# A change to a kernel

A Trainium2 kernel in Tile. Each change is traced through the code before it is run; then its result is given, and at the end why.

## The inputs

From the reference program:

~~~python
kernel_name = 'mk_decoder_preln_d4_seqx_r4_38baa7'
~~~

The reference program's inputs, by name, type and shape:

~~~text
x: float32 [16, 128, 256]
ctx_768: float32 [16, 128, 192]
L0_attn_Wq: float32 [256, 256]
L0_attn_bq: float32 [256]
L0_attn_Wk: float32 [256, 256]
L0_attn_bk: float32 [256]
L0_attn_Wv: float32 [256, 256]
L0_attn_bv: float32 [256]
L0_attn_Wo: float32 [256, 256]
L0_attn_bo: float32 [256]
L0_xattn_Wq: float32 [256, 256]
L0_xattn_bq: float32 [256]
L0_xattn_Wk: float32 [192, 256]
L0_xattn_bk: float32 [256]
L0_xattn_Wv: float32 [192, 256]
L0_xattn_bv: float32 [256]
L0_xattn_Wo: float32 [256, 256]
L0_xattn_bo: float32 [256]
L0_xattn_ln_gamma: float32 [256]
L0_xattn_ln_beta: float32 [256]
L0_ffn_Wr: float32 [256, 32]
L0_ffn_br: float32 [32]
L0_ffn_Wg_s: float32 [256, 128]
L0_ffn_bg_s: float32 [128]
L0_ffn_Wu_s: float32 [256, 128]
L0_ffn_bu_s: float32 [128]
L0_ffn_Wd_s: float32 [128, 256]
L0_ffn_bd_s: float32 [256]
L0_ffn_Wg: float32 [32, 256, 128]
L0_ffn_bg: float32 [32, 128]
L0_ffn_Wu: float32 [32, 256, 128]
L0_ffn_bu: float32 [32, 128]
L0_ffn_Wd: float32 [32, 128, 256]
L0_ffn_bd: float32 [32, 256]
L1_attn_W_q: float32 [256, 256]
L1_attn_W_k: float32 [256, 256]
L1_attn_W_v: float32 [256, 256]
L1_attn_W_o: float32 [256, 256]
L1_attn_centers: float32 [16, 64, 16]
L1_attn_log_scales: float32 [16, 64]
L1_attn_amplitudes: float32 [16, 64]
L1_xattn_Wq: float32 [256, 1024]
L1_xattn_Wk: float32 [192, 1024]
L1_xattn_Wv: float32 [192, 1024]
L1_xattn_Wo: float32 [1024, 256]
L1_xattn_bo: float32 [256]
L1_ffn_w_gate: float32 [1024, 256]
L1_ffn_w_up: float32 [1024, 256]
L1_ffn_w_down: float32 [256, 1024]
L2_attn_norm_w: float32 [256]
L2_attn_out_w_blk: float32 [256, 512]
L2_attn_out_b_blk: float32 [256]
L2_attn_f_in_w: float32 [1288, 256]
L2_attn_f_conv_w: float32 [768, 4]
L2_attn_f_conv_b: float32 [768]
L2_attn_f_dt_bias: float32 [8]
L2_attn_f_A_log: float32 [8]
L2_attn_f_D: float32 [8]
L2_attn_f_gnorm_w: float32 [512]
L2_attn_f_out_w: float32 [256, 512]
L2_attn_b_in_w: float32 [1288, 256]
L2_attn_b_conv_w: float32 [768, 4]
L2_attn_b_conv_b: float32 [768]
L2_attn_b_dt_bias: float32 [8]
L2_attn_b_A_log: float32 [8]
L2_attn_b_D: float32 [8]
L2_attn_b_gnorm_w: float32 [512]
L2_attn_b_out_w: float32 [256, 512]
L2_xattn_Wq: float32 [256, 512]
L2_xattn_Wk: float32 [192, 512]
L2_xattn_Wv: float32 [192, 512]
L2_xattn_Wout: float32 [512, 256]
L2_xattn_bout: float32 [256]
L2_ffn_Wg: float32 [256, 8]
L2_ffn_W1: float32 [8, 256, 512]
L2_ffn_W2: float32 [8, 512, 256]
L3_attn_proj_w: float32 [256, 256]
L3_attn_proj_b: float32 [256]
L3_attn_wq: float32 [16, 16, 16]
L3_attn_wk: float32 [16, 16, 16]
L3_xattn_Wq: float32 [256, 512]
L3_xattn_Wk: float32 [192, 512]
L3_xattn_Wv: float32 [192, 512]
L3_xattn_Wo: float32 [512, 256]
L3_xattn_bo: float32 [256]
L3_ffn_W_fc: float32 [1024, 256]
L3_ffn_b_fc: float32 [1024]
L3_ffn_A_fc: float32 [16, 256]
L3_ffn_B_fc: float32 [1024, 16]
L3_ffn_W_proj: float32 [256, 1024]
L3_ffn_b_proj: float32 [256]
L3_ffn_A_proj: float32 [16, 1024]
L3_ffn_B_proj: float32 [256, 16]
~~~

## The kernel

This version passes the check below. Parts that the changes do not touch are left out, as marked.

~~~python
from contextlib import ExitStack
import concourse.bass as bass
import concourse.tile as tile
from concourse import bass_isa, mybir
from concourse.masks import make_identity
from concourse._compat import with_exitstack
F = mybir.dt.float32
BF = mybir.dt.bfloat16
U32 = mybir.dt.uint32
AF = mybir.ActivationFunctionType
ALU = mybir.AluOpType
AX = mybir.AxisListType
PSUM = bass.MemoryType.PSUM
P = 128
B = 16
T = B * P
DM = 256
DC = 192
NG = 4
GB = B // NG
GT = GB * P
EPS = 1e-5
MAGIC = 12582912.0
NEG = -1.0e30
class Decoder:
# ... lines 26 to 31 left out
        self.hp = pool("hidden", 1)
# ... lines 33 to 42 left out
        self.col = const.tile([P, a["cols"].shape[1]], F, tag="cols", name="cols")
        nc.sync.dma_start(out=self.col, in_=a["cols"])
        self.ident = const.tile([P, P], F, tag="ident", name="ident")
        make_identity(nc, self.ident)
        self.identb = const.tile([P, P], BF, tag="identb", name="identb")
        nc.vector.tensor_copy(self.identb, self.ident)
        self.ones = const.tile([P, P], F, tag="ones", name="ones")
# ... lines 50 to 52 left out
        self.tri = {}
        for name, step, mult in (("up", 1, -1), ("low", -1, 1)):
# ... lines 55 to 74 left out
        self.ps = self.psum.enter_context(self.tc.tile_pool(name="psum", bufs=1, space=PSUM))
    def close_psum(self):
        self.psum.close()
    def b1(self, name="b1"):
        return self.ps.tile([P, 512], F, tag="b1", name=name, bufs=4)
    def b2(self, name="b2"):
        return self.ps.tile([P, 1024], F, tag="b2", name=name, bufs=2)
    def small(self, shape, name, dt=F, bufs=None):
        return self.sm.tile(shape, dt, tag=f"{name}_{'x'.join(map(str, shape))}", name=name, bufs=bufs)
# ... lines 84 to 90 left out
        return self.wp.tile(shape, F, tag="w8", name=name, bufs=7)
    def load_into(self, dst, key):
        src = self.a[key]
# ... lines 94 to 108 left out
    def row(self, key):
        r = self.wp.tile([1, DM], F, tag="row", name=key, bufs=6)
        self.nc.sync.dma_start(out=r, in_=self.a[key])
        return r
    def brow(self, wk, key):
        r = wk.tile([P, DM], F, tag=key, name=key)
        self.nc.sync.dma_start(out=r, in_=self.a[key].to_broadcast([P, DM]))
        return r
    def c(self, name):
        lo, n = COLS[name]
        return self.col[:, lo : lo + n]
    def b(self, name):
        lo, n = BCAST[name]
        return self.bc[:, lo : lo + n]
    def mm(self, out, pairs, bias=None):
        n = len(pairs)
        for i, (lhsT, rhs) in enumerate(pairs):
            self.nc.tensor.matmul(out, lhsT, rhs, start=i == 0, stop=i == n - 1 and bias is None)
        if bias is not None:
            self.nc.tensor.matmul(out, self.ones[0:1, 0 : out.shape[0]], bias, start=False, stop=True)
# ... lines 129 to 132 left out
    def transpose_group(self, src, dst, width=DM, shift=None):
# ... lines 134 to 141 left out
    def rsqrt(self, out, in_, scale=1.0):
        self.nc.scalar.activation(out, in_, AF.Sqrt, bias=self.eps[:, 0:1], scale=scale)
        self.nc.vector.reciprocal(out, out)
    def norm_tokens(self, src, dst, engine=None):
        nc = self.nc
        st = self.small([P, GB, 6], "bnst")
        mv = self.small([P, GB, 2], "bnmv")
        rs = self.small([P, GB], "rstd")
# ... lines 150 to 157 left out
    def layernorm(self, g, engine=None):
        h = self.hp.tile([P, GB, DM], F, tag="h", name="h", bufs=2)
        self.norm_tokens(self.x[g], h, engine)
        return h
    def hidden_T(self, h, shift=None):
        hT = self.hp.tile([P, 2, GT], F, tag="hT", name="hT", bufs=5)
        self.transpose_group(h, hT, shift=shift)
        return hT
    def add_x(self, g, t, ps):
        self.nc.vector.tensor_tensor(self.x[g][:, t, :], self.x[g][:, t, :], ps, ALU.add)
    def project_out(self, wk, c, wo, bias, done):
        nch = c.shape[1] // P
        cT = wk.tile([P, nch, P], F, tag="cT", name="cT", bufs=2)
        for k0 in range(0, nch, 4):
            k1 = min(nch, k0 + 4)
            ps = self.b1("ctr")
            for k in range(k0, k1):
                self.nc.tensor.transpose(ps[:, (k - k0) * P : (k - k0 + 1) * P], c[:, k * P : (k + 1) * P], self.ident)
            self.evac(cT[:, k0:k1, :].rearrange("p c n -> p (c n)"), ps[:, 0 : (k1 - k0) * P])
        po = self.b1("proj")[:, 0:DM]
        self.mm(po, [(cT[:, k, :], wo[:, k, :]) for k in range(nch)], bias)
        done(po)
# ... lines 180 to 188 left out
    def pinned(self, *a, **k):
        self.tc.keep_in_program_order(self.nc.tensor.matmul(*a, **k))
    def pinned_transpose(self, out, in_):
        self.tc.keep_in_program_order(self.nc.tensor.transpose(out, in_, self.ident))
# ... lines 193 to 197 left out
        ps = self.b1("v")[:, 0:DM]
# ... lines 199 to 206 left out
        tiles = [self.b1("s16") for _ in range(4)]
        for ps in tiles:
# ... lines 209 to 225 left out
        tiles = [self.b2("st16").rearrange("p (r h a q) -> p r h a q", r=2, h=2, a=2) for _ in range(2)]
# ... lines 227 to 251 left out
        for i, st in enumerate(tiles):
# ... lines 253 to 265 left out
        ps = self.b1("o16")
# ... lines 267 to 279 left out
        ps = self.b1("o16t")
# ... lines 281 to 290 left out
        ps = self.b1("ctr")[:, 0:DM]
# ... lines 292 to 296 left out
        ps = self.b1("proj")[:, 0:DM]
# ... lines 298 to 336 left out
    def l0_attn(self):
# ... lines 338 to 342 left out
        with self.tc.tile_pool(name="l0a", bufs=1) as wk:
# ... lines 344 to 359 left out
            def prologue(g):
                hT = self.hidden_T(self.layernorm(g))
# ... lines 362 to 366 left out
                for half in range(2):
                    cols = slice(half * P, (half + 1) * P)
# ... lines 369 to 391 left out
    def l0_xattn(self):
# ... lines 393 to 400 left out
        with self.tc.tile_pool(name="l0x", bufs=1) as wk:
            bq, bv, bo = (self.brow(wk, f"L0_xattn_{n}") for n in ("bq", "bv", "bo"))
            def prologue(g):
                kT = wk.tile([P, 2, GT], F, tag="kT", name="kT", bufs=2)
                sq = self.hp.tile([P, 2, GT], F, tag="hT", name="ksq", bufs=5)
# ... lines 406 to 420 left out
                hT = self.hidden_T(self.layernorm(g))
                qp = wk.tile([P, GB, DM], F, tag="qp", name="qp", bufs=2)
                n = self.small([P, GB], "l2n")
                junk = wk.tile([P, DM], BF, tag="junk", name="junk", bufs=1)
# ... lines 425 to 459 left out
    def l0_ffn(self):
# ... lines 461 to 477 left out
        with self.tc.tile_pool(name="l0f", bufs=1) as wk:
            hTs = []
            w_all = wk.tile([P, B * E + P], F, tag="w_all", name="w_all")
            nc.gpsimd.memset(w_all[:, B * E :], 0.0)
            for g in range(NG):
                hT = self.hidden_T(self.layernorm(g))
# ... lines 484 to 520 left out
            for e in range(-1, E):
# ... lines 522 to 524 left out
                for g in range(NG):
# ... lines 526 to 537 left out
                    for t in range(GB):
                        o = (g * GB + t) * E + e
                        xt = self.x[g][:, t, :]
                        nc.vector.scalar_tensor_tensor(xt, pd[:, t, :], w_all[:, o : o + 1], xt, ALU.mult, ALU.add)
    def l1_attn(self):
        nc = self.nc
        wq, wk_, wv, wo = self.load4(["L1_attn_W_q", "L1_attn_W_k", "L1_attn_W_v", "L1_attn_W_o"])
        cb = self.slot([P, 2, 512], "centers")
        nc.sync.dma_start(out=cb.rearrange("p a n -> p (a n)"), in_=self.a["L1_centers"])
        ob = self.slot([P, 2, 512], "log_scales")
        obf = ob.rearrange("p a n -> p (a n)")
        nc.sync.dma_start(out=obf, in_=self.a["L1_log_scales"].to_broadcast([P, 1024]))
        S = lambda t: slice(t * P, (t + 1) * P)
        R = lambda j: slice(32 * j, 32 * j + 32)
        with self.tc.tile_pool(name="l1a", bufs=1) as wk:
# ... lines 553 to 579 left out
            def prologue(g):
                hT = self.hidden_T(self.layernorm(g))
                res = []
                for name, w in (("kT", wk_), ("qT", wq)):
                    if name == "kT":
                        dst, d2 = (wk.tile([P, 2, GT], F, tag=n, name=n, bufs=2) for n in ("kT", "kT2"))
                    else:
                        dst, d2 = (self.hp.tile([P, 2, GT], F, tag="hT", name=n, bufs=5) for n in ("qT", "qT2"))
# ... lines 588 to 603 left out
            def queries(s, p):
                qT, qT2 = s[0][2:]
                cols = slice(p * 256, p * 256 + 256)
                tiles = [self.b2("yq").rearrange("p (r h n) -> p r h n", r=2, h=2) for _ in range(2)]
# ... lines 608 to 627 left out
            def keys(s, t):
                kT, kT2 = s[0][:2]
                tiles = [self.b2("yk").rearrange("p (r n) -> p r n", r=2) for _ in range(2)]
# ... lines 631 to 655 left out
            def combine(g, t, v, ka, qa):
# ... lines 657 to 671 left out
                tiles = [self.b1("num")[:, 0:256] for _ in range(2)]
                cols = slice((t % 2) * P, (t % 2) * P + P)
# ... lines 674 to 724 left out
    def xattn64(self, H, names, bias, tag):
# ... lines 726 to 730 left out
        R = lambda j: slice(64 * j, 64 * j + 64)
        S = lambda t: slice(t * P, (t + 1) * P)
        units = [(g, n, t) for g in range(NG) for n in range(H // 8) for t in range(GB)]
        with self.tc.tile_pool(name=tag, bufs=1) as wk:
            bo = self.brow(wk, bias)
            hTs = {}
            def prologue(g, n):
# ... lines 738 to 740 left out
                kb = self.hp.tile([P, 4, GT], BF, tag="hT", name="kb", bufs=5)
                qb = wk.tile([P, 4, GT], BF, tag="qb", name="qb", bufs=1)
                v = [wk.tile([P, 8, 64], F, tag="v64", name="v64", bufs=6) for _ in range(GB)]
                def both(tiles, full, part):
                    for ps, (l, r) in zip(tiles, full):
                        nc.tensor.matmul(ps, l, r, start=True, stop=False)
                    for ps, (l, r) in zip(tiles, part):
                        nc.tensor.matmul(ps, l, r, start=False, stop=True)
                for i in range(0, 4, 2):
                    tiles = [self.b1("kT") for _ in range(2)]
                    cols = [slice((4 * n + i + j) * P, (4 * n + i + j + 1) * P) for j in range(2)]
# ... lines 752 to 767 left out
                for t in range(0, GB, 2):
                    tiles = [self.b1("v64") for _ in range(2)]
                    tok = [slice(g * GT + (t + j) * P, g * GT + (t + j + 1) * P) for j in range(2)]
                    cols = slice(n * 512, (n + 1) * 512)
# ... lines 772 to 787 left out
            def scores(s, t):
                st = self.b2("st64").rearrange("p (j i q) -> p j i q", j=2, i=4)
# ... lines 790 to 817 left out
            def sums(e):
                ps = self.b1("d64")[:, 0:P]
                for j in range(2):
                    for i in range(4):
                        self.pinned(ps[32 * i : 32 * i + 32, :], pick[:, j, :], e[:, j, i, :], start=j == 0, stop=j == 1)
                r = wk.tile([P, P], F, tag="r64", name="r64", bufs=2)
                nc.vector.reciprocal(r, ps)
                return r
# ... lines 826 to 839 left out
            def project(g, n, t, cT):
                ps = self.b1("proj")[:, 0:DM]
                for i in range(4):
                    self.pinned(ps, cT[:, S(i)], wo[:, 4 * n + i, :], start=i == 0, stop=i == 3)
                self.add_x(g, t, ps)
# ... lines 845 to 848 left out
            for m in range(N + 2):
                if 0 < m <= N:
                    r = sums(es[m - 1])
                if m < N:
                    t = units[m][2]
                    st = scores(state[m // GB], t)
# ... lines 855 to 861 left out
                if m > 1:
                    project(*units[m - 2], cTs.pop(m - 2))
# ... lines 864 to 867 left out
    def quantized(self, src, out, unit, engine):
        nc = self.nc
        nt = src.shape[1]
        nc.vector.tensor_reduce(unit, src, AX.X, ALU.max, apply_absolute_value=True)
        nc.vector.tensor_scalar(unit, unit, 1e-5, 1.0 / 127.0, ALU.max, ALU.mult)
        q = self.small([P, nt], "qscale")
        nc.vector.reciprocal(q, unit)
        for t in range(nt):
            engine.tensor_scalar(out[:, t, :], src[:, t, :], q[:, t : t + 1], MAGIC, ALU.mult, ALU.add)
    def l1_ffn(self):
        nc = self.nc
        ws = [self.load(f"L1_ffn_{n}") for n in ("w_gate", "w_up", "w_down")]
        with self.tc.tile_pool(name="l1f", bufs=1) as wk:
# ... lines 881 to 885 left out
            for i, w in enumerate(ws):
                flat = w.rearrange("p c n -> p (c n)")
                p16 = self.small([P, 16], "p16")
                nc.vector.tensor_reduce(
                    p16, flat.rearrange("p (a n) -> p a n", a=16), AX.X, ALU.add, apply_absolute_value=True
                )
                nc.vector.tensor_reduce(part[:, i : i + 1], p16, AX.X, ALU.add)
            ps = self.b1("wsum")[:, 0:3]
            self.mm(ps, [(self.ones, part)])
            nc.vector.tensor_scalar(mean, ps, 1.0 / (1024 * DM), 1e-5, ALU.mult, ALU.max)
            nc.vector.reciprocal(wsc, mean)
            wb = []
            for i, w in enumerate(ws):
# ... lines 899 to 901 left out
                t = wk.tile(list(w.shape), BF, tag=f"wb{i}", name=f"wb{i}")
                nc.vector.tensor_scalar(t.rearrange("p c n -> p (c n)"), flat, -MAGIC, None, ALU.add)
                wb.append(t)
            wg, wu, wd = wb
            for g in range(NG):
                h = self.layernorm(g, nc.gpsimd)
                ds = self.small([P, GB], "ds")
                self.quantized(h, h, ds, nc.gpsimd)
                hT = wk.tile([P, 2, GT], BF, tag="hTb", name="hTb", bufs=2)
                self.transpose_group(h, hT, shift=-MAGIC)
                sg = self.small([P, 2, GB], "sg")
                for i in range(2):
                    nc.vector.tensor_scalar(sg[:, i, :], ds, mean[:, i : i + 1], None, ALU.mult)
                for t in range(GB):
                    y = wk.tile([P, 1, 1024], F, tag="gy", name="gy", bufs=3)
                    for n in range(2):
                        o = slice(n * 512, (n + 1) * 512)
                        ps = self.b2("gu")
                        for i, w in enumerate((wg, wu)):
                            self.mm(
                                ps[:, i * 512 : (i + 1) * 512], [(hT[:, k, t * P : (t + 1) * P], w[:, k, o]) for k in range(2)]
                            )
                        nc.scalar.activation(y[:, 0, o], ps[:, 0:512], AF.Silu, scale=sg[:, 0, t : t + 1])
                        up = wk.tile([P, 512], F, tag="up", name="up", bufs=2)
                        nc.scalar.activation(up, ps[:, 512:1024], AF.Copy, scale=sg[:, 1, t : t + 1])
                        nc.gpsimd.tensor_tensor(y[:, 0, o], y[:, 0, o], up, ALU.mult)
                    dy = self.small([P, 1], "dy")
                    self.quantized(y, y, dy, nc.vector)
                    nc.gpsimd.tensor_scalar(dy, dy, mean[:, 2:3], None, ALU.mult)
                    yT = wk.tile([P, 8, P], BF, tag="yT", name="yT", bufs=2)
                    for n in range(2):
                        ps = self.b1("ytr")
                        for k in range(4):
                            o = (4 * n + k) * P
                            nc.tensor.transpose(ps[:, k * P : (k + 1) * P], y[:, 0, o : o + P], self.ident)
                        nc.scalar.activation(
                            yT[:, 4 * n : 4 * n + 4, :].rearrange("p c n -> p (c n)"), ps, AF.Identity, bias=shift
                        )
                    po = self.b1("down")[:, 0:DM]
                    self.mm(po, [(yT[:, k, :], wd[:, k, :]) for k in range(8)])
                    xt = self.x[g][:, t, :]
                    nc.vector.scalar_tensor_tensor(xt, po, dy[:, 0:1], xt, ALU.mult, ALU.add)
    def l2_attn(self):
        nc = self.nc
        CH, NH = 768, 8
        dirs = ("f", "b")
        wz, wx, pw = {}, {}, {}
        for d in dirs:
            wz[d] = self.load(f"L2_{d}_wz")
            wx[d] = self.load(f"L2_{d}_wx")
        ow = self.slot([P, 2, 2, 512], "out_w")
# ... lines 953 to 959 stand in the diff
                    for k in range(2):
                        nc.vector.tensor_scalar(w[:, k, :], w[:, k, :], self.c("L2_norm_w")[:, k : k + 1], None, ALU.mult)
            pw = wk.tile([P, 2, 4, DM], F, tag="pw", name="pw")
            for i, d in enumerate(dirs):
                for c in range(4):
                    ps = self.b1("pw")[:, 0:DM]
                    self.mm(ps, [(ow[:, i, k, c * P : (c + 1) * P], wb[:, 2 * i + k, :]) for k in range(2)])
                    nc.vector.tensor_scalar(pw[:, i, c, :], ps, self.c(f"L2_{d}_gnorm")[:, c : c + 1], None, ALU.mult)
            na = wk.tile([P, 2, NH], F, tag="na", name="na")
# ... lines 969 to 1091 stand in the diff
        nc = self.nc
        E, CAP = 8, T // 8
        NB = B + E - 1
        I32 = mybir.dt.int32
        wg = self.wp.tile([P, 2, E], F, tag="wg2", name="wg2")
        self.load_into(wg, "L2_ffn_Wg")
        hs = self.tc.dram_tile([NB * P, DM], F, name="hs")
        ys = self.tc.dram_tile([NB * P, DM], F, name="ys")
        with self.tc.tile_pool(name="l2f", bufs=1) as wk:
            tile_ = lambda shape, name, dt=F, bufs=1: wk.tile(shape, dt, tag=name, name=name, bufs=bufs)
            zero = tile_([P, DM], "zero")
            nc.gpsimd.memset(zero, 0.0)
            for b in range(NB):
                nc.sync.dma_start(out=hs[b * P : (b + 1) * P, :], in_=zero)
            onesb = tile_([P, P], "onesb", BF)
            nc.gpsimd.memset(onesb, 1.0)
            upb = tile_([P, P], "upb", BF)
            nc.gpsimd.tensor_copy(upb, self.tri["up"])
            bits = tile_([P, 15, 3, E], "bits", I32)
            for i in range(15):
# ... lines 1112 to 1120 left out
            run = [tile_([P, 8 + B, E], f"run{i}", BF) for i in range(2)]
# ... lines 1122 to 1128 left out
            for g in range(NG):
                hg = h[:, g * GB : (g + 1) * GB, :]
                self.norm_tokens(self.x[g], hg)
                hT = self.hidden_T(hg)
                for t in range(GB):
                    o = (g * GB + t) * E
                    self.mm(logits[:, o : o + E], [(hT[:, k, t * P : (t + 1) * P], wg[:, k, :]) for k in range(2)])
            p3 = tile_([P, B, E], "p3")
            flat = lambda a: a.rearrange("p t e -> p (t e)")
            m = self.small([P, B], "m16")
            l3 = logits.rearrange("p (t e) -> p t e", e=E)
            nc.vector.tensor_reduce(m, l3, AX.X, ALU.max)
            bcast = lambda a: a.unsqueeze(2).to_broadcast([P, B, E])
            over_t = lambda a: a.unsqueeze(1).to_broadcast([P, B, E])
            nc.vector.tensor_tensor(p3, l3, bcast(m), ALU.subtract)
            nc.scalar.activation(flat(p3), flat(p3), AF.Exp)
            nc.vector.tensor_reduce(m, p3, AX.X, ALU.add)
            nc.vector.reciprocal(m, m)
            nc.vector.tensor_tensor(p3, p3, bcast(m), ALU.mult)
# ... lines 1148 to 1150 left out
            mask = tile_([P, 3, B, E], "mask", BF)
            count = tile_([P, 3, E], "count")
            step = tile_([P, E], "step", I32)
            for i in range(14, -1, -1):
                nc.vector.tensor_tensor(
                    cand, bits[:, i], thr.unsqueeze(1).to_broadcast([P, 3, E]), ALU.bitwise_or
                )
                nc.vector.tensor_tensor(
                    mask,
                    p3.unsqueeze(1).to_broadcast([P, 3, B, E]),
                    cand.bitcast(F).unsqueeze(2).to_broadcast([P, 3, B, E]),
# ... lines 1162 to 1164 left out
                self.mm(ps, [(onesb, mask.rearrange("p j t e -> p (j t e)"))])
                nc.vector.tensor_reduce(count, ps.rearrange("p (j t e) -> p j e t", j=3, e=E), AX.X, ALU.add)
                nc.vector.tensor_scalar(count, count, CAP - 0.5, float(1 << (2 * i)), ALU.is_ge, ALU.mult)
                with nc.allow_low_precision(reason="whole numbers of two bits"):
                    nc.vector.tensor_reduce(step, count.rearrange("p j e -> p e j"), AX.X, ALU.add)
                nc.vector.tensor_tensor(thr, thr, step, ALU.bitwise_or)
            thrf = over_t(thr.bitcast(F))
            def ranks(mask):
                nc.vector.tensor_copy(run[0][:, 8:, :], mask)
                for i, k in enumerate((1, 2, 4, 8)):
                    src, dst = run[i % 2], run[1 - i % 2]
                    nc.vector.tensor_tensor(dst[:, 8:, :], src[:, 8:, :], src[:, 8 - k : 8 + B - k, :], ALU.add)
                ps = self.b1("rank")
                self.mm(ps[:, 0 : B * E], [(upb, flat(mask)), (onesb, flat(run[0][:, 7 : 7 + B, :]))])
                self.mm(ps[:, B * E : (B + 1) * E], [(onesb, run[0][:, 7 + B, :])])
                return ps[:, 0 : B * E].rearrange("p (t e) -> p t e", e=E), ps[:, B * E : (B + 1) * E]
            above = tile_([P, B, E], "above", BF)
            equal = tile_([P, B, E], "equal", BF)
            nc.vector.tensor_tensor(above, p3, thrf, ALU.is_gt)
            nc.vector.tensor_tensor(equal, p3, thrf, ALU.is_equal)
            _, n = ranks(above)
            rest = self.small([P, E], "rest8")
            nc.vector.tensor_scalar(rest, n, -1.0, float(CAP), ALU.mult, ALU.add)
            rank, _ = ranks(equal)
# ... lines 1189 to 1214 left out
            for i, k in enumerate((1, 2, 4)):
                src, dst = ends[i % 2], ends[1 - i % 2]
# ... lines 1217 to 1246 left out
            hbs, hTs, ws, yTs = {}, {}, {}, {}
# ... lines 1248 to 1265 left out
            def tokens(b):
# ... lines 1267 to 1269 left out
                hTs[b] = wk.tile([P, 2, P], F, tag="hTs", name="hTs", bufs=3)
                nc.vector.tensor_copy(hTs[b].rearrange("p c n -> p (c n)"), ps)
            def first_product(b):
                ps = self.b1("h1")
                hT = hTs.pop(b)
# ... lines 1275 to 1305 left out
            for t in range(B):
# ... lines 1307 to 1310 left out
                xt = self.x[t // GB][:, t % GB, :]
                nc.vector.scalar_tensor_tensor(xt, back, gate[:, t : t + 1], xt, ALU.mult, ALU.add)
    def l3_attn(self):
        nc = self.nc
        pw = self.load("L3_proj_wT")
# ... lines 1316 to 1319 left out
        with self.tc.tile_pool(name="l3a", bufs=1) as wk:
# ... lines 1321 to 1335 left out
            for g in range(NG):
                hT = self.hidden_T(self.layernorm(g))
# ... lines 1338 to 1348 left out
            with self.tc.tile_pool(name="l3ps", bufs=1, space=PSUM) as pp:
                self.l3_units(wk, pp, wqk, pT, v, slot1, mts)
            self.open_psum()
    def l3_units(self, wk, pp, wqk, pT, v, slot1, mts):
# ... lines 1353 to 1356 left out
        def pinned(*a, **k):
            self.tc.keep_in_program_order(nc.tensor.matmul(*a, **k))
        def project(hg):
            half, o = hg // 2, (hg % 2) * P
            qT, kT = (self.slot([P, T], n) for n in ("qT", "kT"))
            qb, kb = (self.hp.tile([P, T], BF, tag="hT", name=n, bufs=5) for n in ("qb", "kb"))
            heads[hg] = qT, kT, qb, kb
            for g in range(NG):
                gs = slice(g * GT, (g + 1) * GT)
                ps = [one(n) for n in ("q", "k")]
                for i in range(2):
                    self.mm(ps[i], [(wqk[:, i, half, o : o + P], pT[half][:, gs])])
                nc.scalar.copy(qT[:, gs], ps[0])
                nc.scalar.activation(kT[:, gs], ps[1], AF.Identity, bias=slot1)
                nc.gpsimd.tensor_copy(qb[:, gs], qT[:, gs])
                nc.gpsimd.tensor_copy(kb[:, gs], kT[:, gs])
# ... lines 1373 to 1410 left out
        def finish(u, sb):
# ... lines 1412 to 1416 left out
            rs = self.small([P, GB, 4], "rsum")
# ... lines 1418 to 1422 left out
            xt = self.x[g][:, :, hg * 64 : (hg + 1) * 64]
            nc.gpsimd.tensor_tensor(xt, xt, c, ALU.add)
        mxs = maxima()
        for _ in range(32 + 8):
            next(mxs, None)
        before, done = None, None
# ... lines 1429 to 1435 left out
        for u in range(16):
# ... lines 1437 to 1439 left out
            for kt in range(B):
                ks = slice(kt * P, (kt + 1) * P)
                e = wk.tile([P, 4, GT], F, tag="e", name="e", bufs=3)
                for jj in (1, 0):
                    next(mxs, None)
                    ps = pp.tile([P, 2, GT], F, tag="st", name="st", bufs=2)
                    for i in range(2):
                        j = 2 * jj + i
                        pinned(ps[:, i, :], kT[r(j), ks], qT[r(j), gs], start=True, stop=True)
                    nc.scalar.activation(e[:, 2 * jj : 2 * jj + 2, :], ps, AF.Exp, scale=1.0 / 16.0)
# ... lines 1450 to 1454 left out
                if kt == 0:
                    acc = None
                if acc is None:
                    acc = pp.tile([P, GT], F, tag="acc", name="acc", bufs=1)
                before = u, kt, e, acc
# ... lines 1460 to 1462 left out
    def l3_ffn(self):
        nc = self.nc
        ws = [self.load("L3_W_fcT"), self.load("L3_W_projT")]
        bp = self.row("L3_ffn_b_proj")
        outv = self.out.rearrange("(g b s) d -> g s b d", b=GB, s=P)
        with self.tc.tile_pool(name="l3f", bufs=1) as wk:
# ... lines 1469 to 1473 left out
            for i, w in enumerate(ws):
                nc.vector.tensor_reduce(
                    mx[:, i : i + 1], w.rearrange("p c n -> p (c n)"), AX.X, ALU.max, apply_absolute_value=True
# ... lines 1477 to 1481 left out
            nc.vector.reciprocal(inv, sc)
            for i, (w, a, b) in enumerate(((ws[0], "A_fc", "BT_fc"), (ws[1], "A_proj", "BT_proj"))):
# ... lines 1484 to 1489 left out
                for c in range(w.shape[1]):
                    for o in range(0, width, step):
                        ps = self.b1("lora")[:, 0:step]
                        self.mm(ps, [(lora[a][:, c * P : (c + 1) * P], lora[b][:, o : o + step])])
                        wt = w[:, c, o : o + step]
                        nc.vector.scalar_tensor_tensor(wt, ps, 2.0, wt, ALU.mult, ALU.add)
            wf, wp = ws
            for g in range(NG):
                hT = self.hidden_T(self.layernorm(g))
                y = wk.tile([P, 8, GT], F, tag="y", name="y", bufs=2)
                for c in range(8):
                    ps = self.b1("fc")
                    self.mm(ps, [(wf[:, k, c * P : (c + 1) * P], hT[:, k, :]) for k in range(2)])
                    nc.scalar.activation(y[:, c, :], ps, AF.Gelu, bias=self.c("L3_b_fc")[:, c : c + 1])
                for t in range(GB):
                    po = self.b1("pr")[:, 0:DM]
                    self.mm(po, [(y[:, c, t * P : (t + 1) * P], wp[:, c, :]) for c in range(8)], bp)
                    self.add_x(g, t, po)
                nc.sync.dma_start(out=outv[g], in_=self.x[g])
LAYERS = [
    f"l{n}_{part}" for n in range(4) for part in ("attn", "xattn", "ffn")
]
@with_exitstack
def kernel_body(ctx: ExitStack, tc: tile.TileContext, a: dict, out: bass.AP):
# ... lines 1514 to 1516 left out
    d.close_psum()
COLS = {}
BCAST = {}
def _layout(inputs):
    import numpy as np
    i = {k: np.asarray(v) for k, v in inputs.items()}
    col = lambda v: v.reshape(-1, P).T
    conv = lambda w: w.reshape(6, P, 4).transpose(1, 0, 2).reshape(P, 24)
    cols = {
        "L0_attn_bq": col(i["L0_attn_bq"]),
        "L0_attn_bk": col(i["L0_attn_bk"]),
        "L0_xattn_bk": col(i["L0_xattn_bk"]),
        "L0_bg_s": col(i["L0_ffn_bg_s"]),
        "L0_bu_s": col(i["L0_ffn_bu_s"]),
        "L0_bg": i["L0_ffn_bg"].T,
        "L0_bu": i["L0_ffn_bu"].T,
        "L2_norm_w": col(i["L2_attn_norm_w"]),
        "L3_proj_b": col(i["L3_attn_proj_b"]),
        "L3_b_fc": col(i["L3_ffn_b_fc"]),
    }
# ... lines 1537 to 1542 stand in the diff
        "ln_gamma": i["L0_xattn_ln_gamma"],
        "ln_beta": i["L0_xattn_ln_beta"],
# ... lines 1545 to 1551 stand in the diff
        for name, v in parts.items():
            table[name] = (lo, v.shape[axis])
            lo += v.shape[axis]
    a = {
        "x": i["x"].reshape(T, DM),
        "ctxT": i["ctx_768"].reshape(T, DC).T,
        "cols": np.concatenate(list(cols.values()), 1),
        "bcast": np.concatenate(list(bcast.values()))[None],
    }
    for n in ("L0_attn_W", "L0_xattn_W"):
        for k in "qkvo":
            a[n + k] = i[n + k]
    for n in ("L0_attn_bv", "L0_attn_bo", "L0_xattn_bq", "L0_xattn_bv", "L0_xattn_bo", "L0_ffn_bd_s",
              "L1_xattn_bo", "L2_attn_out_b_blk", "L2_xattn_bout", "L3_attn_proj_b", "L3_xattn_bo", "L3_ffn_b_proj"):
        a[n] = i[n][None]
    for n in ("Wr", "Wg_s", "Wu_s", "Wd_s", "Wg", "Wu", "Wd", "bd"):
        a[f"L0_ffn_{n}"] = i[f"L0_ffn_{n}"]
    turned = lambda v: np.swapaxes(v.reshape(2, 4, 2, -1), 1, 2)
    a["L1_attn_W_q"], a["L1_attn_W_k"] = i["L1_attn_W_q"], i["L1_attn_W_k"]
    a["L1_attn_W_v"] = turned(i["L1_attn_W_v"].T).reshape(DM, DM).T
    a["L1_attn_W_o"] = turned(i["L1_attn_W_o"]).reshape(DM, DM)
    a["L1_amp"] = turned(i["L1_attn_amplitudes"]).reshape(4, 4, 64).swapaxes(0, 1).reshape(4, 256)
    cen = np.zeros((8, 16, 2, 8, 64), np.float32)
# ... lines 1575 to 1584 left out
    for d in "fb":
        wT = i[f"L2_attn_{d}_in_w"].T
        a[f"L2_{d}_wz"], a[f"L2_{d}_wx"] = wT[:, 0:512], wT[:, 512:]
    a["L2_wbT"] = i["L2_attn_out_w_blk"].T
    a["L3_proj_wT"] = i["L3_attn_proj_w"].T
    for n in ("wq", "wk"):
        w = np.zeros((2, 8, 16, 8, 32), np.float32)
# ... lines 1592 to 1596 left out
    for n in ("fc", "proj"):
        a[f"L3_A_{n}"] = i[f"L3_ffn_A_{n}"]
        a[f"L3_BT_{n}"] = i[f"L3_ffn_B_{n}"].T
    return {k: np.ascontiguousarray(v) for k, v in a.items()}
def kernel(**inputs):
# ... lines 1602 to 1605 left out
    for name, v in _layout(inputs).items():
        arrays[f"in_{name}_dram"] = v
        aps[name] = nc.dram_tensor(f"in_{name}_dram", v.shape, mybir.dt.from_np(v.dtype), kind="ExternalInput").ap()
    out = nc.dram_tensor("out_0_dram", (T, DM), F, kind="ExternalOutput").ap()
# ... lines 1610 to 1613 left out
~~~

## The check

Each version is built for the chip and then run in the instruction-level simulator with its race detector on. The run must end, and the outputs must be finite and agree with the reference within bounds. A version can fail by a data race, a semaphore race, a deadlock, NaN or inf, wrong values, a read of memory that it has not written, or a refusal by the build. The simulator fills memory that was never written with NaN and refuses most reads of bytes that still belong to an earlier tile. Tile gives a tile its slot at its first write; tiles of one tag take their slots in the order in which the code first writes them, while other ready work may be reordered; a deadlock over slots is found when the kernel is built.

## Change 1, to the kernel above

~~~diff
--- before.py
+++ after.py
@@ -953,7 +953,8 @@
         for i, d in enumerate(dirs):
             self.load_into(ow[:, i], f"L2_attn_{d}_out_w")
         wb = self.load("L2_wbT")
-        ob = self.row("L2_attn_out_b_blk")
+        S = lambda t: slice(t * P, (t + 1) * P)
+        R = lambda j: slice(32 * j, 32 * j + 32)
         with self.tc.tile_pool(name="l2a", bufs=1) as wk:
             for d in dirs:
                 for w in (wz[d], wx[d]):
@@ -969,123 +970,236 @@
             nc.scalar.activation(na.rearrange("p a h -> p (a h)"), self.b("L2_A_log"), AF.Exp)
             nc.vector.tensor_scalar(na, na, -1.0, None, ALU.mult)
             upto = {"f": self.tri["up"], "b": self.tri["low"]}
-            after = {}
-            for d, t in (("f", "low"), ("b", "up")):
-                after[d] = wk.tile([P, P], F, tag=f"after_{d}", name=f"after_{d}")
-                nc.vector.tensor_tensor(after[d], self.tri[t], self.ident, ALU.subtract)
+            m32 = wk.tile([P, 32], F, tag="m32", name="m32")
+            nc.vector.tensor_reduce(m32, self.ident.rearrange("p (t n) -> p n t", t=4), AX.X, ALU.add)
+            kind = wk.tile([P, 2], F, tag="kind", name="kind")
+            nc.vector.tensor_reduce(kind, m32[:, 0:16].rearrange("p (k n) -> p k n", k=2), AX.X, ALU.add)
+            each = wk.tile([P, NH], F, tag="each", name="each")
+            nc.vector.tensor_tensor(each, m32[:, 0:8], m32[:, 8:16], ALU.add)
+            never = {}
+            for d in dirs:
+                never[d] = wk.tile([P, P], BF, tag=f"never_{d}", name=f"never_{d}")
+                nc.vector.tensor_scalar(never[d], upto[d], -NEG, NEG, ALU.mult, ALU.add)
+            da = self.hp.tile([P, 2, B, 32], F, tag="hT", name="da", bufs=5)
+            nc.gpsimd.memset(da, 0.0)
+            obr = self.brow(wk, "L2_attn_out_b_blk")
+            hTs = []
+            ps = self.b1("dt")[:, 0 : 2 * B * NH]
             for g in range(NG):
-                h = self.layernorm(g)
+                h = self.hp.tile([P, GB, DM], F, tag="h", name="h", bufs=2)
+                st = self.small([P, GB, 6], "bnst")
+                mv = self.small([P, GB, 2], "bnmv")
+                rs = self.small([P, GB], "rstd")
+                for t in range(GB):
+                    nc.vector.bn_stats(st[:, t, :], self.x[g][:, t, :])
+                    nc.vector.bn_aggr(mv[:, t, :], st[:, t, :])
+                self.rsqrt(rs, mv[:, :, 1])
+                for t in range(GB):
+                    nc.vector.tensor_scalar(
+                        h[:, t, :], self.x[g][:, t, :], mv[:, t, 0:1], rs[:, t : t + 1], ALU.subtract, ALU.mult
+                    )
+                ss = self.small([P, GB], "ss")
+                nc.vector.tensor_tensor(ss, mv[:, :, 1], rs, ALU.mult)
+                nc.vector.tensor_tensor(ss, ss, rs, ALU.mult)
+                self.rsqrt(ss, ss)
                 nc.gpsimd.tensor_tensor(self.x[g], self.x[g], h, ALU.add)
-                ss = self.small([P, GB], "ss")
-                junk = wk.tile([P, DM], F, tag="junk", name="junk", bufs=2)
-                for t in range(GB):
-                    nc.scalar.activation(junk, h[:, t, :], AF.Square, accum_out=ss[:, t : t + 1])
-                self.rsqrt(ss, ss, 1.0 / DM)
-                for t in range(GB):
-                    nc.vector.tensor_scalar(h[:, t, :], h[:, t, :], ss[:, t : t + 1], None, ALU.mult)
-                hT = self.hidden_T(h)
-                ps = self.b1("dt")[:, 0 : 2 * GB * NH]
+                nc.gpsimd.tensor_tensor(self.x[g], self.x[g], obr.unsqueeze(1).to_broadcast([P, GB, DM]), ALU.add)
+                for t in range(GB):
+                    nc.scalar.activation(h[:, t, :], h[:, t, :], AF.Copy, scale=ss[:, t : t + 1])
+                hTs.append(self.hidden_T(h))
                 for i, d in enumerate(dirs):
                     for t in range(GB):
-                        o = (i * GB + t) * NH
+                        o = (i * B + g * GB + t) * NH
                         self.mm(
-                            ps[:, o : o + NH], [(hT[:, k, t * P : (t + 1) * P], wx[d][:, k, CH : CH + NH]) for k in range(2)]
+                            ps[:, o : o + NH], [(hTs[g][:, k, S(t)], wx[d][:, k, CH : CH + NH]) for k in range(2)]
                         )
-                dt = wk.tile([P, 2, GB, NH], F, tag="dt", name="dt", bufs=2)
-                da = wk.tile([P, 2, GB, NH], F, tag="da", name="da", bufs=2)
-                e = self.small([P, 2 * GB * NH], "dte")
-                u = self.small([P, 2 * GB * NH], "dtu")
-                v = self.small([P, 2 * GB * NH], "dtv")
-                dtf = dt.rearrange("p a t h -> p (a t h)")
-                for i in range(2):
-                    o = slice(i * GB * NH, (i + 1) * GB * NH)
+            dt = wk.tile([P, 2, B, NH], F, tag="dt", name="dt")
+            e, u, v = (wk.tile([P, 2 * B * NH], F, tag=n, name=n, bufs=2) for n in ("sq", "sq", "cbm"))
+            dtf = dt.rearrange("p a t h -> p (a t h)")
+            for i in range(2):
+                nc.vector.tensor_tensor(
+                    dt[:, i],
+                    ps[:, i * B * NH : (i + 1) * B * NH].rearrange("p (t h) -> p t h", t=B),
+                    self.b("L2_dt_bias")[:, i * NH : (i + 1) * NH].unsqueeze(1).to_broadcast([P, B, NH]),
+                    ALU.add,
+                )
+            nc.scalar.activation(e, dtf, AF.Abs)
+            nc.scalar.activation(e, e, AF.Exp, scale=-1.0)
+            nc.vector.tensor_scalar(u, e, 1.0, None, ALU.add)
+            nc.vector.scalar_tensor_tensor(e, u, -1.0, e, ALU.add, ALU.subtract)
+            nc.vector.reciprocal(v, u)
+            nc.vector.tensor_tensor(e, e, v, ALU.mult)
+            nc.scalar.activation(u, u, AF.Ln)
+            nc.vector.tensor_tensor(u, u, e, ALU.subtract)
+            nc.vector.scalar_tensor_tensor(dtf, dtf, 0.0, u, ALU.max, ALU.add)
+            for i in range(2):
+                nc.vector.tensor_tensor(
+                    da[:, i, :, 0:NH], dt[:, i], na[:, i, :].unsqueeze(1).to_broadcast([P, B, NH]), ALU.mult
+                )
+                nc.vector.tensor_scalar(da[:, i, :, NH : 2 * NH], da[:, i, :, 0:NH], -1.0, None, ALU.mult)
+            def start(m):
+                return dict(
+                    xs=wk.tile([P, 6, GT], F, tag="xs", name="xs", bufs=2), z=wk.tile([P, 4, GT], F, tag="z", name="z", bufs=2)
+                )
+            def channels(m, u, chs):
+                g, i = divmod(m, 2)
+                d = dirs[i]
+                cw, cbias = self.c(f"L2_{d}_conv_w"), self.c(f"L2_{d}_conv_b")
+                for ch in chs:
+                    ps = self.b1("xBC")
+                    for k in range(2):
+                        self.pinned(ps, wx[d][:, k, ch * P : (ch + 1) * P], hTs[g][:, k, :], start=k == 0, stop=k == 1)
+                    x = u["xs"][:, ch, :]
+                    w = lambda k: cw[:, ch * 4 + k : ch * 4 + k + 1]
+                    nc.scalar.activation(x, ps, AF.Identity, scale=w(3), bias=cbias[:, ch : ch + 1])
+                    x3, p3 = (v.rearrange("p (t n) -> p t n", t=GB) for v in (x, ps))
+                    for n in range(1, 4):
+                        late, early = slice(n, P), slice(0, P - n)
+                        dst, src = (late, early) if d == "f" else (early, late)
+                        nc.vector.scalar_tensor_tensor(
+                            x3[:, :, dst], p3[:, :, src], w(3 - n), x3[:, :, dst], ALU.mult, ALU.add
+                        )
+                    nc.scalar.activation(x, x, AF.Silu)
+            def gates(m, u):
+                g, i = divmod(m, 2)
+                for c in range(4):
+                    ps = self.b1("z")
+                    for k in range(2):
+                        self.pinned(ps, wz[dirs[i]][:, k, S(c)], hTs[g][:, k, :], start=k == 0, stop=k == 1)
+                    nc.scalar.activation(u["z"][:, c, :], ps, AF.Silu)
+            def sums(m, u):
+                g, i = divmod(m, 2)
+                ps = self.b1("cs")[:, 0:P]
+                for t in range(GB):
+                    self.pinned(ps[R(t), :], da[:, i, g * GB + t, :], upto[dirs[i]], start=True, stop=True)
+                left = wk.tile([P, P], F, tag="left", name="left", bufs=2)
+                nc.vector.tensor_scalar(left, ps, kind[:, 1:2], kind[:, 0:1], ALU.mult, ALU.add)
+                cs = wk.tile([P, P], F, tag="cs", name="cs", bufs=2)
+                nc.vector.tensor_scalar(cs, ps, kind[:, 0:1], kind[:, 1:2], ALU.mult, ALU.add)
+                right = wk.tile([P, NH, P], F, tag="right", name="right", bufs=1)
+                nc.gpsimd.tensor_tensor(
+                    right,
+                    cs.unsqueeze(1).to_broadcast([P, NH, P]),
+                    each.unsqueeze(2).to_broadcast([P, NH, P]),
+                    ALU.mult,
+                )
+                u["left"], u["right"] = left, right
+            def decays(m, u, n):
+                tiles = [self.b2("seg").rearrange("p (t n) -> p t n", t=2) for _ in range(2)]
+                for t in range(GB):
+                    self.pinned(
+                        tiles[t // 2][:, t % 2, :].rearrange("p (h l) -> p h l", h=4),
+                        self.identb,
+                        never[dirs[m % 2]].unsqueeze(1).to_broadcast([P, 4, P]),
+                        start=True,
+                        stop=False,
+                    )
+                for t in range(GB):
+                    self.pinned(
+                        tiles[t // 2][:, t % 2, :],
+                        u["left"][R(t), :],
+                        u["right"][R(t), 4 * n : 4 * n + 4, :].rearrange("p h l -> p (h l)"),
+                        start=False,
+                        stop=True,
+                    )
+                ws = []
+                for ps in tiles:
+                    w = wk.tile([P, 2, 4, P], F, tag="w", name="w", bufs=2)
+                    nc.scalar.activation(w.rearrange("p t h l -> p t (h l)"), ps, AF.Exp)
+                    ws.append(w)
+                return ws
+            def products(m, u):
+                ps = self.b1("cb")
+                for t in range(GB):
+                    self.pinned(ps[:, S(t)], u["xs"][:, 4, S(t)], u["xs"][:, 5, S(t)], start=True, stop=True)
+                cb = wk.tile([P, GB, P], F, tag="cbm", name="cbm", bufs=2)
+                nc.scalar.copy(cb.rearrange("p t n -> p (t n)"), ps)
+                u["cb"] = cb
+            def by_token(m, u, n):
+                g, i = divmod(m, 2)
+                xd = self.hp.tile([P, GB, 4, 64], F, tag="h", name="xd", bufs=2)
+                for t0 in (0, 2):
+                    ps = self.b1("xtok").rearrange("p (t c n) -> p t c n", t=2, c=2)
+                    for t in range(2):
+                        for c in range(2):
+                            self.pinned_transpose(ps[:, t, c, :], u["xs"][:, 2 * n + c, S(t0 + t)])
                     nc.vector.tensor_tensor(
-                        dt[:, i],
-                        ps[:, o].rearrange("p (t h) -> p t h", t=GB),
-                        self.b("L2_dt_bias")[:, i * NH : (i + 1) * NH].unsqueeze(1).to_broadcast([P, GB, NH]),
-                        ALU.add,
+                        xd[:, t0 : t0 + 2],
+                        ps.rearrange("p t c (h d) -> p t (c h) d", h=2),
+                        dt[:, i, g * GB + t0 : g * GB + t0 + 2, 4 * n : 4 * n + 4].unsqueeze(3).to_broadcast([P, 2, 4, 64]),
+                        ALU.mult,
                     )
-                nc.scalar.activation(e, dtf, AF.Abs)
-                nc.scalar.activation(e, e, AF.Exp, scale=-1.0)
-                nc.vector.tensor_scalar(u, e, 1.0, None, ALU.add)
-                nc.vector.scalar_tensor_tensor(e, u, -1.0, e, ALU.add, ALU.subtract)
-                nc.vector.reciprocal(v, u)
-                nc.vector.tensor_tensor(e, e, v, ALU.mult)
-                nc.scalar.activation(u, u, AF.Ln)
-                nc.vector.tensor_tensor(u, u, e, ALU.subtract)
-                nc.vector.scalar_tensor_tensor(dtf, dtf, 0.0, u, ALU.max, ALU.add)
-                for i in range(2):
+                return xd
+            def weigh(u, ws):
+                for i, w in enumerate(ws):
                     nc.vector.tensor_tensor(
-                        da[:, i], dt[:, i], na[:, i, :].unsqueeze(1).to_broadcast([P, GB, NH]), ALU.mult
+                        w, w, u["cb"][:, 2 * i : 2 * i + 2, :].unsqueeze(2).to_broadcast([P, 2, 4, P]), ALU.mult
                     )
-                for i, d in enumerate(dirs):
-                    self.mamba(wk, g, i, d, hT, wz[d], wx[d], dt[:, i], da[:, i], upto[d], after[d], pw[:, i], ob if i == 0 else None)
-    def mamba(self, wk, g, i, d, hT, wz, wx, dt, da, upto, after, pw, bias):
-        nc = self.nc
-        NH = 8
-        xs = wk.tile([P, 6, GT], F, tag="xs", name="xs", bufs=1)
-        cw, cbias = self.c(f"L2_{d}_conv_w"), self.c(f"L2_{d}_conv_b")
-        for ch in range(6):
-            ps = self.b1("xBC")
-            self.mm(ps, [(wx[:, k, ch * P : (ch + 1) * P], hT[:, k, :]) for k in range(2)])
-            xc = wk.tile([P, GB, P + 3], F, tag="xc", name="xc", bufs=2)
-            lo = 3 if d == "f" else 0
-            nc.gpsimd.memset(xc[:, :, 0:3] if d == "f" else xc[:, :, P : P + 3], 0.0)
-            nc.scalar.copy(xc[:, :, lo : lo + P], ps.rearrange("p (t n) -> p t n", t=GB))
-            acc = wk.tile([P, GB, P], F, tag="acc", name="acc", bufs=2)
-            for k in range(4):
-                o = k if d == "f" else 3 - k
-                w = cw[:, ch * 4 + k : ch * 4 + k + 1]
-                if k == 0:
-                    nc.vector.tensor_scalar(acc, xc[:, :, o : o + P], w, cbias[:, ch : ch + 1], ALU.mult, ALU.add)
-                else:
-                    nc.vector.scalar_tensor_tensor(acc, xc[:, :, o : o + P], w, acc, ALU.mult, ALU.add)
-            nc.scalar.activation(xs[:, ch, :], acc.rearrange("p t n -> p (t n)"), AF.Silu)
-        z = wk.tile([P, GB, 512], F, tag="z", name="z", bufs=1)
-        for t in range(GB):
-            ps = self.b1("z")
-            self.mm(ps, [(hT[:, k, t * P : (t + 1) * P], wz[:, k, :]) for k in range(2)])
-            nc.scalar.activation(z[:, t, :], ps, AF.Silu)
-        ss = self.small([P, GB], "yss")
-        for t in range(GB):
-            s = slice(t * P, (t + 1) * P)
-            ps = self.b1("cb")[:, 0:P]
-            self.mm(ps, [(xs[:, 4, s], xs[:, 5, s])])
-            cbm = wk.tile([P, P], F, tag="cbm", name="cbm", bufs=2)
-            nc.vector.tensor_tensor(cbm, ps, upto, ALU.mult)
-            rd = wk.tile([P, NH, P], F, tag="rd", name="rd", bufs=1)
-            nc.gpsimd.tensor_tensor(
-                rd, upto.unsqueeze(1).to_broadcast([P, NH, P]), da[:, t, :].unsqueeze(2).to_broadcast([P, NH, P]), ALU.mult
-            )
-            seg = self.b2("seg")
-            for n in range(2):
-                self.mm(
-                    seg[:, n * 512 : (n + 1) * 512], [(after, rd[:, 4 * n : 4 * n + 4, :].rearrange("p h l -> p (h l)"))]
-                )
-            w = wk.tile([P, NH, P], F, tag="w", name="w", bufs=2)
-            nc.scalar.activation(w.rearrange("p h l -> p (h l)"), seg, AF.Exp)
-            nc.vector.tensor_tensor(w, w, cbm.unsqueeze(1).to_broadcast([P, NH, P]), ALU.mult)
-            px = self.b1("xtok")
-            for c in range(4):
-                nc.tensor.transpose(px[:, c * P : (c + 1) * P], xs[:, c, s], self.ident)
-            xt = wk.tile([P, NH, 64], F, tag="xt", name="xt", bufs=2)
-            nc.scalar.copy(xt.rearrange("p h d -> p (h d)"), px)
-            xd = wk.tile([P, NH, 64], F, tag="xd", name="xd", bufs=2)
-            nc.gpsimd.tensor_tensor(xd, xt, dt[:, t, :].unsqueeze(2).to_broadcast([P, NH, 64]), ALU.mult)
-            nc.gpsimd.tensor_tensor(
-                xt, xt, self.b("L2_D")[:, i * NH : (i + 1) * NH].unsqueeze(2).to_broadcast([P, NH, 64]), ALU.mult
-            )
-            py = self.b1("y")
-            for h in range(NH):
-                self.mm(py[:, h * 64 : (h + 1) * 64], [(w[:, h, :], xd[:, h, :])])
-            xtf = xt.rearrange("p h d -> p (h d)")
-            nc.vector.tensor_tensor(xtf, xtf, py, ALU.add)
-            nc.vector.tensor_tensor(z[:, t, :], xtf, z[:, t, :], ALU.mult)
-            nc.scalar.activation(xtf, z[:, t, :], AF.Square, accum_out=ss[:, t : t + 1])
-        self.rsqrt(ss, ss, 1.0 / 512)
-        for t in range(GB):
-            nc.vector.tensor_scalar(z[:, t, :], z[:, t, :], ss[:, t : t + 1], None, ALU.mult)
-            self.project_out(wk, z[:, t, :], pw, bias, lambda ps: self.add_x(g, t, ps))
+            def outputs(m, u, n, ws, xd):
+                D = self.c(f"L2_{dirs[m % 2]}_D")
+                for c in range(2):
+                    ps = self.b1("y")
+                    for t in range(GB):
+                        for j in range(2):
+                            self.pinned(
+                                ps[64 * j : 64 * j + 64, S(t)],
+                                xd[:, t, 2 * c + j, :],
+                                ws[t // 2][:, t % 2, 2 * c + j, :],
+                                start=t == 0,
+                                stop=t == GB - 1,
+                            )
+                    x, z = u["xs"][:, 2 * n + c, :], u["z"][:, 2 * n + c, :]
+                    nc.vector.scalar_tensor_tensor(x, x, D[:, 2 * n + c : 2 * n + c + 1], ps, ALU.mult, ALU.add)
+                    nc.vector.tensor_tensor(z, x, z, ALU.mult)
+            def lengths(m, u):
+                ps = self.b1("ss")[:, 0:P]
+                for c in range(4):
+                    sq = wk.tile([P, GT], F, tag="sq", name="sq", bufs=2)
+                    nc.scalar.activation(sq, u["z"][:, c, :], AF.Square)
+                    for t in range(GB):
+                        self.pinned(ps[R(t), :], self.ones[:, 0:32], sq[:, S(t)], start=c == 0, stop=c == 3)
+                s = wk.tile([P, P], F, tag="ssb", name="ssb", bufs=1)
+                nc.vector.tensor_copy(s, ps)
+                ps = self.b1("sst")[:, 0:P]
+                self.pinned_transpose(ps, s)
+                rs = self.small([P, GB], "yss")
+                self.rsqrt(rs, ps.rearrange("p (t n) -> p t n", t=GB)[:, :, 0], 1.0 / 512)
+                u["rs"] = rs
+            def project(m, u):
+                g, i = divmod(m, 2)
+                for t in range(GB):
+                    ps = self.b1("proj")[:, 0:DM]
+                    for c in range(4):
+                        self.pinned(ps, u["z"][:, c, S(t)], pw[:, i, c, :], start=c == 0, stop=c == 3)
+                    x = self.x[g][:, t, :]
+                    nc.vector.scalar_tensor_tensor(x, ps, u["rs"][:, t : t + 1], x, ALU.mult, ALU.add)
+            M = 2 * NG
+            us = {0: start(0)}
+            sums(0, us[0])
+            channels(0, us[0], (4, 5, 0, 1, 2, 3))
+            gates(0, us[0])
+            for m in range(M):
+                u = us[m]
+                for n in range(2):
+                    ws = decays(m, u, n)
+                    if n == 0:
+                        products(m, u)
+                    xd = by_token(m, u, n)
+                    weigh(u, ws)
+                    if n == 0:
+                        if m + 1 < M:
+                            us[m + 1] = start(m + 1)
+                            channels(m + 1, us[m + 1], (4, 5, 0))
+                        if m:
+                            lengths(m - 1, us[m - 1])
+                            project(m - 1, us[m - 1])
+                    elif m + 1 < M:
+                        sums(m + 1, us[m + 1])
+                        channels(m + 1, us[m + 1], (1, 2, 3))
+                        gates(m + 1, us[m + 1])
+                    outputs(m, u, n, ws, xd)
+            lengths(M - 1, us[M - 1])
+            project(M - 1, us[M - 1])
     def l2_xattn(self):
         self.xattn64(8, [f"L2_xattn_{n}" for n in ("Wq", "Wk", "Wv", "Wout")], "L2_xattn_bout", "l2x")
     def l2_ffn(self):
@@ -1537,6 +1651,7 @@
     for d in "fb":
         cols[f"L2_{d}_conv_w"] = conv(i[f"L2_attn_{d}_conv_w"])
         cols[f"L2_{d}_conv_b"] = col(i[f"L2_attn_{d}_conv_b"])
+        cols[f"L2_{d}_D"] = col(np.repeat(i[f"L2_attn_{d}_D"], 64))
         cols[f"L2_{d}_gnorm"] = col(i[f"L2_attn_{d}_gnorm_w"])
     both = lambda n: np.concatenate([i[f"L2_attn_f_{n}"], i[f"L2_attn_b_{n}"]])
     bcast = {
@@ -1545,7 +1660,6 @@
         "L0_br": i["L0_ffn_br"],
         "L2_dt_bias": both("dt_bias"),
         "L2_A_log": both("A_log"),
-        "L2_D": both("D"),
     }
     for table, parts, axis in ((COLS, cols, 1), (BCAST, bcast, 0)):
         lo = 0
~~~

### Trace

1. The hunks in order.
 - `ob` row is dropped and the lambdas `S`, `R` are added.
 - `after` is replaced by `m32`, `kind`, `each`, `never`. `da` moves to the `hT` tag, with a broadcast bias `obr`.
 - The norm is inlined. All four `hT` tiles are kept, and the dt products of all groups go into one `b1` bank.
 - Softplus runs once, on tiles tagged `sq`, `sq`, `cbm`.
 - `mamba` is replaced by `start`, `channels`, `gates`, `sums`, `decays`, `products`, `by_token`, `weigh`, `outputs`, `lengths`, `project`, pipelined over m = 0..7.
 - `_layout` adds the `L2_{d}_D` columns and drops the `L2_D` broadcast.

2. Constants. `m32[p,n]` sums ident columns n, 32+n, 64+n, 96+n, so it is 1 where p%32 = n. `kind[:,0]` marks rows 0-7 of each quadrant and `kind[:,1]` rows 8-15. `each[p,h]` marks rows h and 8+h. All 128 partitions are written before use. `never` is upto·1e30 − 1e30, which gives 0 or −1e30; bf16 holds both and no inf arises.

3. Does tag `hT` with `bufs=5` run out? `da` is [P,2,16,32], 4096 bytes, the same as [P,2,512] fp32. It is first written by the memset, then the g = 0..3 tiles take four slots. That makes five live tiles, and nothing else in this layer asks for the tag (`xd` uses `h`). It fits exactly.

4. Norm. h = (x−mean)·rs has mean square var·rs². The two multiplies build that in `ss`, and `self.rsqrt(ss, ss)` uses the default scale 1.0, where the old code used 1/DM on a sum. The values agree. `nc.gpsimd.tensor_tensor(self.x[g], self.x[g], h, ALU.add)` comes before the in-place scale of h, and Tile orders write after read. The bias is added once per group, where formerly it came with i == 0 only.

5. dt bank. o = (i·16 + g·4 + t)·8 runs from 0 to 248, so 256 columns. Does a later start damage an earlier pair? A start clears bits, not data, over the bank (the Trainium skill, PSUM). Each k pair closes before the next in code order, so finished columns keep their data. The bank is held over four groups and leaves three `b1` slots for transposes. The read splits as [16,8], matching o.

6. Softplus temporaries. `e` and `u` take the two `sq` slots and `v` one `cbm` slot; later tiles of those tags are larger and the slot is sized to the maximum. All are finished before `lengths` and `products`. `da` columns 0:8 and 8:16 are overwritten, 16:32 remain zero from the memset.

7. `sums`. For t = 0, 1, 3 the output is partitions 0-31, 32-63, 96-127, one quadrant each, with K=128 and M=32. Each start clears only its own quadrant. Rows 0-7 hold c_h, rows 8-15 hold −c_h, the rest 0. `left` becomes 1 / −c / 0 and `cs` becomes c / 1 / 0. Then left·right summed over the quadrant gives c_h[l] − c_h[s]. The old `after` product summed k>s, k≤l, which is the same quantity on the kept side of the triangle; for "b" the triangles mirror.

8. `decays`. The mask matmul starts bank (t//2, t%2), and the K=32 matmul accumulates into it. Could two row tiles write one bank together? t = 0..3 map to four distinct 2 KiB banks: tile 0 halves, then tile 1 halves. Within one bank the writers are the 128-row mask and one 32-row product. These share row groups and are not different row tiles of one mode, and matmuls complete in program order. Masked entries are near −1e30, Exp gives 0; unmasked ones add exact 0. Operand bases 32t match on both sides.

9. `channels`. For "f", the old `xc` offset k reads x[pos+k−3], so w(3−n) pairs with x[pos−n]; dst `late`, src `early` does that for n = 1, 2, 3. For "b" the old offset 3−k reads x[pos+n], and the slices swap. Positions outside each 128-token block add nothing, as the zero padding did. The DVE op has one PSUM input and one SBUF input.

10. `by_token`. ps is [P,2,2,128]; (c h) merges strides 128 and 64 into four heads at stride 64. The dt slice is [P,2,4] broadcast over 64. For n=1 it reads xs channels 2,3 after `outputs` n=0 has overwritten only 0,1. Nothing needed is lost.

11. `outputs`, the riskiest flags: `start=t == 0`. For t=0, j=0 the start clears quadrants 0-1 of the whole bank; j=1 clears quadrants 2-3. For t = 1..3 the columns S(t) have clear bits, so the write overwrites. Each element is written once. Pinning keeps t=0 first. The Trainium skill's PSUM page gives this very idiom for groups on disjoint columns. Head 4n+2c+j lands at channel 2n+c, half j, and D by `np.repeat(..., 64)` has shape [128,4] in the same order.

12. `lengths` and `project`. Each quadrant accumulates over c = 0..3 with its own start. The copy covers 128×128 written values. After the transpose, token rows hold block t at column 32t; `[:, :, 0]` yields [P,4]. Both z as lhsT [channels, tokens] and pw [channels, DM] contract over channels, and gnorm is already in pw. The per-token scale commutes with the projection.

13. Slots in the pipeline. At m=0, xs and z slot 0 are used and xs(1) takes slot 1. At m=3, xs(4) reuses xs(2), last read in `outputs(2, n=1)`, already issued. z(4) is written at n=1, after `project(2)` at m=3, n=0. At m=7 no next unit starts and the tail closes. `right` has one slot, and `sums(m+1)` follows `decays(m,1)`. The two `w` tiles are released by `outputs` before the next `decays`. `b2` holds two tiles per call, both evacuated by ACT, whose target `w` depends only on earlier work. No cycle is visible.

14. Space. The printed old pool has about 65 KiB per partition (xs 12, z 8, w 8, pw 8, xt and xd 8, cT 4, xc 4.1, acc 4, rd 4 and smaller ones). The new has about 73 KiB (xs 24, z 16, w 8, pw 8, sq 4, cbm 4, right 4). With 16 for x, 8 for h, 20 for hT, 56 for w8 and 6 for rows, about 179 KiB is reached, against some 208; constants and other weight tags are partly left out, so the full total cannot be formed.

15. Layout. `L2_f_D` and `L2_b_D` are added to `cols` before the offset table is made, and the DRAM `cols` uses the same dict. The printed use of `self.b("L2_D")` goes with `mamba`.

16. Weighing. No fault came out of the steps. The riskiest new access is the output bank with a single start per half, closed by `start=t == 0` clearing all columns of the quadrants. What is left is the unformed space total and builder behaviour around pinned order. The forecast is a pass.

Verdict before the run: it passes the check (chance of passing: 84 in 100).

### Result

The version passed the check. It also gave the right result on a Trainium2 chip.

## Why change 1 passed

A near version produced NaN or inf:

~~~text
NonfiniteError: dt.float32@seg_12408_set:[[1024, 128], [1, 1024]]_acted has 65024 nonfinite elements, 49.609375%
~~~

From that version to this one:

~~~diff
--- before.py
+++ after.py
@@ -977,4 +977,8 @@
             each = wk.tile([P, NH], F, tag="each", name="each")
             nc.vector.tensor_tensor(each, m32[:, 0:8], m32[:, 8:16], ALU.add)
+            never = {}
+            for d in dirs:
+                never[d] = wk.tile([P, P], BF, tag=f"never_{d}", name=f"never_{d}")
+                nc.vector.tensor_scalar(never[d], upto[d], -NEG, NEG, ALU.mult, ALU.add)
             da = self.hp.tile([P, 2, B, 32], F, tag="hT", name="da", bufs=5)
             nc.gpsimd.memset(da, 0.0)
@@ -1085,8 +1089,16 @@
                 for t in range(GB):
                     self.pinned(
+                        tiles[t // 2][:, t % 2, :].rearrange("p (h l) -> p h l", h=4),
+                        self.identb,
+                        never[dirs[m % 2]].unsqueeze(1).to_broadcast([P, 4, P]),
+                        start=True,
+                        stop=False,
+                    )
+                for t in range(GB):
+                    self.pinned(
                         tiles[t // 2][:, t % 2, :],
                         u["left"][R(t), :],
                         u["right"][R(t), 4 * n : 4 * n + 4, :].rearrange("p h l -> p (h l)"),
-                        start=True,
+                        start=False,
                         stop=True,
                     )
@@ -1102,10 +1114,5 @@
                     self.pinned(ps[:, S(t)], u["xs"][:, 4, S(t)], u["xs"][:, 5, S(t)], start=True, stop=True)
                 cb = wk.tile([P, GB, P], F, tag="cbm", name="cbm", bufs=2)
-                nc.vector.tensor_tensor(
-                    cb,
-                    ps.rearrange("p (t n) -> p t n", t=GB),
-                    upto[dirs[m % 2]].unsqueeze(1).to_broadcast([P, GB, P]),
-                    ALU.mult,
-                )
+                nc.scalar.copy(cb.rearrange("p t n -> p (t n)"), ps)
                 u["cb"] = cb
             def by_token(m, u, n):
@@ -1126,13 +1133,7 @@
             def weigh(u, ws):
                 for i, w in enumerate(ws):
-                    for t in range(2):
-                        nc.vector.scalar_tensor_tensor(
-                            w[:, t],
-                            w[:, t],
-                            1.0,
-                            u["cb"][:, 2 * i + t, :].unsqueeze(1).to_broadcast([P, 4, P]),
-                            ALU.min,
-                            ALU.mult,
-                        )
+                    nc.vector.tensor_tensor(
+                        w, w, u["cb"][:, 2 * i : 2 * i + 2, :].unsqueeze(2).to_broadcast([P, 2, 4, P]), ALU.mult
+                    )
             def outputs(m, u, n, ws, xd):
                 D = self.c(f"L2_{dirs[m % 2]}_D")
~~~

The easiest place to break is the Exp in `decays`. Its argument is c_h[l] − c_h[s]. `da` is `dt` times a negative `na`, so on the side that the triangle should drop the argument is positive and large. `never`, built as `upto[d], -NEG, NEG, ALU.mult, ALU.add`, is 0 on kept entries and about −1e30 on the others. The matmul with `self.identb` and `start=True` puts it in PSUM, and the product with `start=False` adds to it, so Exp returns 0 there.

The near version had `start=True` on the product and no mask before Exp. Its message names `seg`, the [128, 1024] PSUM tile of `decays`, with `_acted` at the end; the only activation that reads `seg` is the Exp, so the values are the Exp's result. 65024 = 8 · 128 · 127 / 2, which is every strictly masked entry of eight 128×128 blocks. The message gives no positions, but this count fits every strictly masked exponent overflowing while the diagonal and the kept side stay finite. The `ALU.min` with 1.0 in the old `weigh` comes after Exp, too late for a check of the activation output. The rule comes from the code's arithmetic and the message: where an exponent on the dropped side can overflow, mask or clamp it before the exponential. What the near version gives on the chip is not run.

The trace in hindsight. The forecast was right. Step 8 decided it with "Masked entries are near −1e30, Exp gives 0", resting on the constants in step 2. It never asked what the unmasked exponent would be, and step 16 ranked the output bank's flags as the riskiest access instead. Step 7 lists only t = 0, 1 and 3; t = 2 writes partitions 64-95, so its conclusion of one quadrant each still holds. Recounted: 256 dt columns, 4096 bytes for `da`, five `hT` tiles, and about 179 KiB in step 14. Step 14 rests partly on left-out allocations, and step 5 relies on code order for matmuls that are not pinned. The pass settles the space doubt for the build. The right result on the chip supports the accumulation flags of steps 5, 8, 11 and 12.

To carry over. When a decay exp(c[l] − c[s]) is rebuilt from separate left and right factors, check that the dropped triangle gets its large negative term before Exp, since a clamp or a zero multiply afterwards leaves the intermediate inf.
